# A change to a kernel

A Trainium2 kernel in raw Bass. Each change is traced through the code before it is run; then its result is given, and at the end why.

## The inputs

From the reference program:

~~~python
kernel_name = 'mk_cond_resid_d2_seqx_r4_60f772'
~~~

The reference program's inputs, by name, type and shape:

~~~text
x: float32 [4, 512, 512]
cond_2048: float32 [4, 512]
L0_cond_W_emb: float32 [512, 1024]
L0_cond_b_emb: float32 [1024]
L0_cond_g_norm: float32 [512]
L0_cond_W_qkv: float32 [512, 1536]
L0_cond_g_q: float32 [32]
L0_cond_g_k: float32 [32]
L0_cond_W_out: float32 [512, 512]
L1_cond_W_ih: float32 [512, 1536]
L1_cond_W_hh: float32 [512, 1536]
L1_cond_b_ih: float32 [1536]
L1_cond_b_hh: float32 [1536]
~~~

## The kernel

This version passes the check below. Parts that the changes do not touch are left out, as marked.

~~~python
from contextlib import ExitStack
import concourse.bass as bass
from concourse import mybir
ALU = mybir.AluOpType
ACT = mybir.ActivationFunctionType
F32 = mybir.dt.float32
F32R = mybir.dt.float32r
AX_X = mybir.AxisListType.X
P = 128
B, T, D = 4, 512, 512
HEADS = 16
DH = D // HEADS
KT = D // P
TT = T // P
G = HEADS // 4
EPS = 1e-6
BLK = P // B
QD = 32
N_TILES = G * TT
N_QUADS = G * TT
LAG = 6
ALL_TILES = B * N_TILES
ALL_QUADS = B * N_QUADS
N_SLOTS = ALL_QUADS + LAG + 1
N_BLK = T // BLK
RING = 36
HIST = 16
ENTRY = 3 * 17
GCOL = 3 * P
LEAD = 12
WAVE = 8
FETCH_LEAD = 17
ADD = 8
def attention_gru_kernel(nc, x, cond, W_emb, b_emb, g_norm, W_qkv, g_q, g_k, W_out,
                         W_ih, W_hh, b_ih, b_hh, out):
    with ExitStack() as ctx:
        def sb(name, shape):
            return ctx.enter_context(nc.sbuf_tensor(name, shape, F32))
        def sem(name):
            return ctx.enter_context(nc.semaphore(name))
        wqkv = sb("wqkv", [P, KT, 3 * D])
        whh = wqkv
        wih = sb("wih", [P, KT, 3 * D])
        wout = sb("wout", [P, KT, D])
        ident = sb("ident", [P, P])
        g_row = sb("g_row", [P, 2, 4, DH])
        condT = sb("condT", [P, KT, B])
        bembT = sb("bembT", [P, 2 * KT])
        gnT = sb("gnT", [P, KT])
        mod_all = sb("mod_all", [P, B, 2 * KT])
        b_in = sb("b_in", [P, GCOL])
        b_hid = sb("b_hid", [P, GCOL])
        x1T = sb("x1T", [P, KT, B, T])
        wemb = x1T[:].rearrange("p k b t -> p (k b t)")[:, 0:KT * 2 * D].rearrange("p (k n) -> p k n", k=KT)
        xb = sb("xb", [P, TT, D])
# ... lines 56 to 63 left out
        qk_rs = sb("qk_rs", [P, 2, 8])
        qn = sb("qn", [P, 2, 2 * P])
        norm_qk = sb("norm_qk", [P, 2, 2 * P])
# ... lines 67 to 74 left out
        out_rows = xb_flat[:, 0:D]
# ... lines 76 to 78 left out
        rT = sb("rT", [P, P])
        znT = sb("znT", [P, 2, P])
        r_pair = sb("r_pair", [P, 16, 2])
        v_pair = sb("v_pair", [P, 16, 2])
        z_trip = sb("z_trip", [P, 16, 3])
        with ExitStack() as attention_only:
            qkT = attention_only.enter_context(nc.sbuf_tensor("qkT", [P, 2, 2, T], F32))
            probs = attention_only.enter_context(nc.sbuf_tensor("probs", [P, 4, T], F32))
            probsT = attention_only.enter_context(nc.sbuf_tensor("probsT", [P, 4, TT, P], F32))
            v_sb = attention_only.enter_context(nc.sbuf_tensor("v_sb", [P, G, TT, P], F32))
            xnT = attention_only.enter_context(nc.sbuf_tensor("xnT", [P, 2, KT, T], F32))
            sq = attention_only.enter_context(nc.sbuf_tensor("sq", [P, 2, 2 * P], F32))
# ... lines 91 to 93 left out
        gi_spill = nc.dram_tensor("gi_spill", (2, B, P, GCOL), F32, kind="Internal").ap()
        ps = ctx.enter_context(nc.psum_tensor("ps", [P, 8, 512], F32))
        SC, PO, PJ, PM = (0, 1, 2, 3), 4, (5, 6), 7
        pj = lambda n: SC[n] if n < 4 else PJ[n % 2]
        X_SLOT, Y_SLOT, XN_SLOT = 2, 7, 11
        def piece_of(slot):
            b, u = divmod(slot, N_TILES)
            if not 0 <= slot < ALL_TILES:
                return None
            if b >= 1 and X_SLOT <= u < X_SLOT + KT:
                return "x", b, u - X_SLOT
            if b >= 1 and Y_SLOT <= u < Y_SLOT + KT:
                return "y", b - 1, u - Y_SLOT
            if b < B - 1 and XN_SLOT <= u < XN_SLOT + KT:
                return "xn", b + 1, u - XN_SLOT
            return None
        X_BANKS = (PO, PJ[0], PJ[1], PM)
        GI_BANKS, ROW_BANK = (6, 7), 7
        (ld_cond, ld_emb, ld_wqkv, ld_wout, ld_wih, ld_whh, ld_bias, ld_gi0, ld_gi1, ld_gi2, ld_gi3, ld_x, ld_g, st_gi, st_out) = (
            sem(n) for n in ("ld_cond", "ld_emb", "ld_wqkv", "ld_wout", "ld_wih", "ld_whh", "ld_bias", "ld_gi0", "ld_gi1", "ld_gi2", "ld_gi3",
                             "ld_x", "ld_g", "st_gi", "st_out"))
        s = {n: sem(n) for n in (
            "ident_zero", "ident_ready", "emb_done", "bemb1", "gn_ready", "pm_zero", "embT_done", "mod_ready", "gk_ready",
            "ssq_done", "rstd_done", "xr_ready", "xn_ps", "xnT_dve", "xnT_act", "x_ps",
            "xT_ready", "out_sent", "pool_waited",
            "proj_done", "sq_done", "ss_done", "recip_done", "half_ready", "norm_done", "ms_done", "qkms_done", "qkrs_done", "qn_done", "tqk_done", "qkT_ready",
# ... lines 120 to 123 left out
            "za_done", "zb_done", "na_done", "nb_done", "out_added", "rows_ps", "rows_ready")}
        def step_banks(step):
            first = 3 * (step % 2)
            return first, first + 1, first + 2
        def seed_parts(block_no, wave):
            first = (block_no * BLK + wave * WAVE) % RING
            count = min(WAVE, RING - first)
            done = wave * WAVE
            return [part for part in ((first, done, count), (0, done + count, WAVE - count)) if part[2] > 0]
        ld_gi = (ld_gi0, ld_gi1, ld_gi2, ld_gi3)
        def gi_landed(block_no, wave):
            return 16 * sum(2 * 4 * len(seed_parts(n, wave)) for n in range(block_no + 1))
        def elements(step, half):
            first = step % HIST * ENTRY + 3 + 24 * half
            return hist_flat[:, first:first + 24]
        def next_elements(step, half):
            first = (step + 1) % HIST * ENTRY + 3 + 24 * half - 1
            return hist_flat[:, first:first + 24]
        block = ctx.enter_context(nc.Block())
        @block.sync
        def _(sp):
            nat = lambda w: w.rearrange("(k p) n -> p k n", p=P)
            sp.dma_start(xb[:], x[0].rearrange("(t p) f -> p t f", p=P)).then_inc(ld_x, 16)
            sp.dma_start(wemb, nat(W_emb)).then_inc(ld_emb, 16)
            sp.wait_ge(ld_emb, 16)
            sp.dma_start(wqkv[:], nat(W_qkv)).then_inc(ld_wqkv, 16)
            for b in range(B):
                sp.wait_ge(s["xT_ready"], (b * KT + KT))
                if b < B - 1:
                    sp.dma_start(xb[:], x[b + 1].rearrange("(t p) f -> p t f", p=P)).then_inc(ld_x, 16)
            def spill(n, b):
                sp.wait_ge(s["gi_evac"], B * n + b + 1)
                if n >= 2 and b == 0:
                    for wave in range(4):
                        sp.wait_ge(ld_gi[wave], gi_landed(n - 2, wave))
                sp.dma_start(gi_spill[n % 2, b], gi_image[:, b, :]).then_inc(st_gi, 16)
            def fetch(n, wave, j):
                for first, done, count in seed_parts(n, wave):
                    rows = slice(QD * j + done, QD * j + done + count)
                    sp.dma_start(seeds[QD * j:QD * j + B, first:first + count, 0:2 * P],
                                 gi_spill[n % 2, :, rows, 0:2 * P]).then_inc(ld_gi[wave], 16)
                    sp.dma_start(seeds[QD * j + B:QD * j + 2 * B, first:first + count, 2 * P:3 * P],
                                 gi_spill[n % 2, :, rows, 2 * P:3 * P]).then_inc(ld_gi[wave], 16)
            def send_rows(m, b):
                sp.wait_ge(s["rows_ready"], KT * (m + 1))
                sp.dma_start(out[b, m * BLK:m * BLK + BLK, :], out_rows[BLK * b:BLK * b + BLK, :]).then_inc(st_out, 16)
            sp.wait_ge(s["seeds_clear"], 2)
            for b in range(B):
                spill(0, b)
            sp.wait_ge(st_gi, 16 * B)
            for wave in range(4):
                for j in range(4):
                    fetch(0, wave, j)
            spill(1, 0)
            for step in range(T):
                m, u = divmod(step, BLK)
                n, due = divmod(step + FETCH_LEAD, BLK)
                if 1 <= n < N_BLK and due < 16:
                    wave, j = divmod(due, 4)
                    if due == 0:
                        sp.wait_ge(st_gi, 16 * B * (n + 1))
                    sp.wait_ge(s["seeded"], step + 2)
                    fetch(n, wave, j)
                ahead, due = divmod(step + LEAD - 7, BLK)
                if ahead + 1 < N_BLK and due % 6 == 0 and due < 6 * B and step + LEAD - 7 >= 6:
                    spill(ahead + 1, due // 6)
                if m > 0 and 24 <= u < 24 + B:
                    send_rows(m - 1, u - 24)
            for b in range(B):
                send_rows(N_BLK - 1, b)
            sp.wait_ge(st_out, 16 * B * N_BLK)
        @block.gpsimd
        def _(pool):
            def await_on_pool(semaphore, value):
                pool.wait_ge(semaphore, value)
                pool.sem_inc(s["pool_waited"], 1)
            nc.gpsimd.memset(ident[:], 0.0).then_inc(s["ident_zero"], 1)
            pool.wait_ge(s["ident_zero"], 1)
            nc.gpsimd.affine_select(out=ident[:], in_=ident[:], compare_op=ALU.not_equal, fill=1.0, base=0,
                                    pattern=[[-1, P]], channel_multiplier=1).then_inc(s["ident_ready"], 1)
            nc.gpsimd.memset(half_neg[:], -0.5).then_inc(s["half_ready"], 1)
            def rms_of_rows(batch):
                await_on_pool(s["ssq_done"], (batch + 1))
                nc.gpsimd.tensor_scalar(ms[:], ssq[:], D * EPS, None, ALU.add).then_inc(s["ms_done"], 1)
                await_on_pool(s["ms_done"], (batch + 1))
                nc.gpsimd.tensor_tensor(rstd[:], ms[:], half_neg[:, 0:TT], ALU.pow).then_inc(s["rstd_done"], 1)
            await_on_pool(s["half_ready"], 1)
            rms_of_rows(0)
            pool.dma_start(wout[:], W_out.rearrange("(k p) n -> p k n", p=P)).then_inc(ld_wout, 16)
            pool.dma_start(wih[:], W_ih.rearrange("(k p) n -> p k n", p=P)).then_inc(ld_wih, 16)
            for j in range(4):
                quarter = slice(QD * j, QD * j + QD)
                for tile, source in ((b_in, b_ih), (b_hid, b_hh)):
                    pool.dma_start(tile[quarter, :].rearrange("p (n x) -> p n x", x=QD),
                                   source.rearrange("(n j x) -> j n x", j=4, x=QD)[j].partition_broadcast(QD)
                                   ).then_inc(ld_bias, 16)
            await_on_pool(s["gk_ready"], 1)
            for slot in range(N_SLOTS + 1):
                n, done = slot - 1, slot - LAG - 2
                if 0 <= n < ALL_TILES:
                    await_on_pool(s["ss_done"], n + 1)
                    nc.gpsimd.tensor_scalar(qk_ms[:, n % 2], qk_ss[:, n % 2], DH * EPS, None, ALU.add).then_inc(s["qkms_done"], 1)
                    await_on_pool(s["qkms_done"], n + 1)
                    nc.gpsimd.tensor_tensor(qk_rs[:, n % 2], qk_ms[:, n % 2], half_neg[:], ALU.pow).then_inc(s["qkrs_done"], 1)
                    await_on_pool(s["qkrs_done"], n + 1)
                    nc.gpsimd.tensor_tensor(norm_qk[:, n % 2].rearrange("p (h d) -> p h d", d=DH),
                                            g_row[:].rearrange("p a h d -> p (a h) d"),
                                            qk_rs[:, n % 2, :].unsqueeze(2).broadcast_to([P, 8, DH]), ALU.mult).then_inc(s["norm_done"], 1)
                    if n % N_TILES == 8 and n // N_TILES < B - 1:
                        rms_of_rows(n // N_TILES + 1)
                if 0 <= done < ALL_QUADS and done % TT == TT - 1:
                    b, g = divmod(done // TT, G)
                    await_on_pool(s["oT_ready"], b * G + g + 2)
                    await_on_pool(s["xT_ready"], b * KT + KT)
                    nc.gpsimd.tensor_tensor(xT[:, b % 2, g, :], xT[:, b % 2, g, :], oT[:, g, :], ALU.add).then_inc(s["ox_ready"], 1)
                if slot == ALL_TILES + 1:
                    await_on_pool(s["proj_done"], ALL_TILES)
                    pool.dma_start(whh[:], W_hh.rearrange("(k p) n -> p k n", p=P)).then_inc(ld_whh, 16)
            nc.gpsimd.memset(seeds[:, RING // 2:RING, 0:2 * P], 0.0).then_inc(s["seeds_clear"], 1)
        @block.tensor
        def _(pe):
            def transpose(dst, src):
                return nc.tensor.transpose(dst, src, ident[:])
            pe.wait_ge(ld_cond, 16 * (KT + 2))
            pe.wait_ge(ld_emb, 16)
            pe.wait_ge(s["pm_zero"], 1)
            for k in range(KT):
                for j in range(4):
                    last = nc.tensor.matmul(ps[QD * j:QD * j + B, PM, 0:2 * P], condT[:, k, :],
                                            wemb[:, k, :].rearrange("p (c j x) -> p c j x", c=2 * KT, j=4)[:, :, j, :],
                                            start=(k == 0), stop=(k == KT - 1), tile_position=(0, QD * j))
            last.then_inc(s["emb_done"], 1)
            pe.wait_ge(s["ident_ready"], 1)
            pe.wait_ge(s["mod_ready"], 1)
            for c in range(KT):
                for t in range(TT):
                    if c == 0:
                        pe.wait_ge(s["xr_ready"], t + 1)
                    last = transpose(ps[:, SC[c], P * t:P * t + P], xr[:, t, P * c:P * c + P])
                last.then_inc(s["xn_ps"], 1)
            for c in range(KT):
                for t in range(TT):
                    last = transpose(ps[:, X_BANKS[c], P * t:P * t + P], xb[:, t, P * c:P * c + P])
                last.then_inc(s["x_ps"], 1)
            pe.wait_ge(ld_wqkv, 16)
            def await_piece(slot):
                piece = piece_of(slot)
                if piece is not None:
                    kind, b, c = piece
                    if kind == "x":
                        pe.wait_ge(s["xT_ready"], b * KT + c + 1)
                    elif kind == "y":
                        pe.wait_ge(s["x1_ready"], b * KT + c + 1)
                    elif c % 2 == 0:
                        pe.wait_ge(s["xnT_dve"], 2 * b + c // 2 + 1)
                    else:
                        pe.wait_ge(s["xnT_act"], 2 * b + c // 2 + 1)
            def transpose_qk(i):
                if i == 0:
                    pe.wait_ge(s["xT_ready"], KT)
                else:
                    pe.wait_ge(s["qkT_ready"], i)
                await_piece(i + 1)
                pe.wait_ge(s["qn_done"], i + 1)
                for a in range(2):
                    last = transpose(ps[:, PM, P * a:P * a + P], qn[:, i % 2, P * a:P * a + P])
                last.then_inc(s["tqk_done"], 1)
            def out_projection(c, bank):
                for k in range(KT):
                    last = nc.tensor.matmul(ps[:, bank, :], wout[:, k, P * c:P * c + P], oT[:, k, :],
                                            start=(k == 0), stop=(k == KT - 1))
                last.then_inc(s["y_done"], 1)
            def run_piece(slot):
                kind, b, c = piece_of(slot)
                pe.wait_ge(s["qkT_ready"], slot - 1)
                if kind == "x":
                    for t in range(TT):
                        last = transpose(ps[:, PM, P * t:P * t + P], xb[:, t, P * c:P * c + P])
                    last.then_inc(s["x_ps"], 1)
                elif kind == "xn":
                    pe.wait_ge(s["xr_ready"], b * TT + TT)
                    for t in range(TT):
                        last = transpose(ps[:, PM, P * t:P * t + P], xr[:, t, P * c:P * c + P])
                    last.then_inc(s["xn_ps"], 1)
                else:
                    pe.wait_ge(ld_wout, 16)
                    pe.wait_ge(s["oT_ready"], b * G + G + 1)
                    out_projection(c, PM)
            for slot in range(N_SLOTS):
                n, i, m = slot, slot - 2, slot - LAG
                def transpose_rexp():
                    pe.wait_ge(s["rexp_done"], m)
                    transpose(ps[:, PJ[slot % 2], 3 * P:4 * P], rexp[:]).then_inc(s["rtr_done"], 1)
                def project(k):
                    b, tile = divmod(n, N_TILES)
                    g, t = divmod(tile, TT)
                    return nc.tensor.matmul(ps[:, pj(n), 0:3 * P], xnT[:, b % 2, k, P * t:P * t + P],
                                            wqkv[:, k, :].rearrange("p (a g n) -> p a g n", a=3, g=G)[:, :, g, :],
                                            start=(k == 0), stop=(k == KT - 1))
                if 0 <= m - 1 and (i < ALL_TILES or m == ALL_QUADS):
                    transpose_rexp()
                if 0 <= m < ALL_QUADS:
# ... lines 326 to 328 left out
                    for hh in range(4):
# ... lines 330 to 336 left out
                        nc.tensor.matmul(ps[:, SC[hh], :], qkT[head, g % 2, 0, P * q:P * q + P], qkT[head, g % 2, 1, :],
                                         start=True, stop=True, tile_position=(DH * hh, 0)).then_inc(s["s_done"], 1)
                        if hh == 0 and i >= ALL_TILES:
                            transpose_rexp()
# ... lines 341 to 353 left out
                                start=(kc == 0), stop=(kc == TT - 1), tile_position=(0, QD * hh))
                    last.then_inc(s["pv_done"], 1)
                if n < ALL_TILES:
                    if n % N_TILES == 0:
                        pe.wait_ge(s["xnT_dve"], 2 * (n // N_TILES) + 2)
                        pe.wait_ge(s["xnT_act"], 2 * (n // N_TILES) + 2)
                    if n >= 6:
# ... lines 361 to 382 left out
            for c in range(KT):
                out_projection(c, SC[c])
            pe.wait_ge(ld_wih, 16)
            pe.wait_ge(ld_whh, 16)
            def gi_piece(k, gates, b, block_no, bank):
                first, width = (0, 2 * P) if gates == GATES_RZ else (2 * P, P)
                for j in range(4):
                    last = nc.tensor.matmul(ps[QD * j:QD * j + QD, bank, first:first + width],
                                            x1T[:, k, b, BLK * block_no:BLK * block_no + BLK],
                                            gate_cols(wih[:, k, :], gates, j), start=(k == 0), stop=(k == KT - 1),
                                            tile_position=(0, QD * j))
                return last
            GATES_RZ, GATE_N = slice(0, 2), 2
            PIECES = [[(k, GATES_RZ)] for k in range(KT)] + [[(0, GATE_N), (1, GATE_N)], [(2, GATE_N), (3, GATE_N)]]
            def hidden_side(bank, gates, chunks, step, half):
                for k in (2 * half, 2 * half + 1):
                    first = step % HIST * ENTRY + 3 * (1 + B * k) + 1
                    for j in range(4):
                        weights = whh[:, k, :].rearrange("p (g c j x) -> p g c j x", c=KT, j=4, x=QD)[:, gates, chunks, j, :]
                        last = nc.tensor.matmul(ps[QD * j:QD * j + B, bank, 0:P],
                                                hist_flat[:, first:first + 3 * B - 2:3], weights,
                                                start=False, stop=False, skip_group_check=True, tile_position=(0, QD * j))
                return last
            R_GATE, ZN_GATES = 0, slice(1, 3)
            ALL_CHUNKS, CHUNKS_A, CHUNKS_B = slice(0, 4), slice(0, 2), slice(2, 4)
# ... lines 408 to 420 left out
            def rows_of_block(m, c):
                for b in range(B):
                    last = nc.tensor.matmul(ps[BLK * b:BLK * b + BLK, ROW_BANK, P * c:P * c + P],
                                            x1T[:, c, b, BLK * m:BLK * m + BLK], ident[:], start=True, stop=True,
                                            tile_position=(0, BLK * b))
                return last
            for step in range(T):
# ... lines 428 to 440 left out
                if n < N_BLK and q < 6 * B and step + LEAD >= 12:
                    b, i = divmod(q, 6)
                    if i == 0:
                        pe.wait_ge(s["gi_evac"], B * n + b - 1)
                        if b == 1 and n >= 3:
                            pe.wait_ge(s["rows_ready"], KT * (n - 2))
                    for k, gates in PIECES[i]:
                        last = gi_piece(k, gates, b, n, GI_BANKS[b % 2])
                    if i == 5:
                        last.then_inc(s["gi_done"], 1)
                if m > 0 and 15 <= u < 15 + KT:
                    if u == 15:
                        pe.wait_ge(s["out_added"], BLK // ADD * m)
                        if m + 1 == N_BLK:
                            pe.wait_ge(s["rows_ready"], KT * (m - 1))
                        else:
                            pe.wait_ge(s["gi_evac"], B * (m + 2))
                    rows_of_block(m - 1, u - 15).then_inc(s["rows_ps"], 1)
            pe.wait_ge(s["out_added"], T // ADD)
            pe.wait_ge(s["rows_ready"], KT * (N_BLK - 1))
            for c in range(KT):
                rows_of_block(N_BLK - 1, c).then_inc(s["rows_ps"], 1)
        @block.scalar
        def _(act):
            for k in range(KT):
                act.dma_start(condT[:, k, :], cond[:, P * k:P * k + P].rearrange("b p -> p b"),
                             allow_slow_non_contiguous=True).then_inc(ld_cond, 16)
            act.dma_start(bembT[:], b_emb.rearrange("(k p) -> p k", p=P), allow_slow_non_contiguous=True).then_inc(ld_cond, 16)
            act.dma_start(gnT[:], g_norm.rearrange("(k p) -> p k", p=P), allow_slow_non_contiguous=True).then_inc(ld_cond, 16)
            for hh in range(4):
                act.dma_start(g_row[:, 0, hh, :], g_q.partition_broadcast(P)).then_inc(ld_g, 16)
                act.dma_start(g_row[:, 1, hh, :], g_k.partition_broadcast(P)).then_inc(ld_g, 16)
            def sum_squares(part):
                for t in part:
                    last = nc.scalar.activation(xr[:, t, :], xb[:, t, :], ACT.Square, accum_out=ssq[:, t:t + 1])
                if part[-1] == TT - 1:
                    last.then_inc(s["ssq_done"], 1)
            act.wait_ge(ld_x, 16)
            sum_squares(range(TT))
            act.wait_ge(ld_g, 128)
            nc.scalar.mul(g_row[:, 1], g_row[:, 1], DH ** 0.5).then_inc(s["gk_ready"], 1)
            def scaled_rows(b, c, bank):
                act.wait_ge(s["xn_ps"], b * KT + c + 1)
                nc.scalar.activation(xnT[:, b % 2, c, :], ps[:, bank, :], ACT.Identity,
                                     bias=mod_all[:, b, KT + c:KT + c + 1],
                                     scale=mod_all[:, b, c:c + 1]).then_inc(s["xnT_act"], 1)
            def raw_rows(b, c, bank):
                act.wait_ge(s["x_ps"], b * KT + c + 1)
                if b >= 2 and c == 0:
                    act.wait_ge(s["x1_ready"], (b - 1) * KT)
                nc.scalar.activation(xT[:, b % 2, c, :], ps[:, bank, :], ACT.Copy).then_inc(s["xT_ready"], 1)
            act.wait_ge(s["mod_ready"], 1)
            for c in (1, 3):
                scaled_rows(0, c, SC[c])
            for c in range(KT):
                raw_rows(0, c, X_BANKS[c])
            for slot in range(N_SLOTS):
                j, i, m = slot - 1, slot - 2, slot - LAG
                if 0 <= j < ALL_TILES:
# ... lines 500 to 514 left out
                def evacuate_qk(i):
                    g, t = divmod(i, TT)
                    act.wait_ge(s["tqk_done"], i + 1)
                    nc.scalar.activation(qkT[:, g % 2, :, P * t:P * t + P],
                                         ps[:, PM, 0:2 * P].rearrange("p (a t) -> p a t", a=2),
                                         ACT.Copy).then_inc(s["qkT_ready"], 1)
# ... lines 521 to 540 left out
                if b < B - 1 and u in (7, 8):
                    act.wait_ge(ld_x, 16 * (b + 2))
                    sum_squares((0, 1) if u == 7 else (2, 3))
            def seed(step):
                r_bank, zna_bank, znb_bank = step_banks(step)
                nc.scalar.activation(ps[:, r_bank, 0:P], seeds[:, step % RING, 0:P], ACT.Copy)
                nc.scalar.activation(ps[:, zna_bank:znb_bank + 1, 0:P].rearrange("p h (g n) -> p h g n", g=2),
                                     seeds[:, step % RING, P:3 * P].rearrange("p (g h n) -> p h g n", g=2, h=2),
                                     ACT.Copy).then_inc(s["seeded"], 1)
            def copy_rows(c):
                nc.scalar.activation(out_rows[:, P * c:P * c + P], ps[:, ROW_BANK, P * c:P * c + P],
                                     ACT.Copy).then_inc(s["rows_ready"], 1)
            act.wait_ge(s["banks_open"], 1)
            act.wait_ge(s["pairs_ready"], 1)
# ... lines 555 to 557 left out
            for step in range(T):
# ... lines 559 to 562 left out
                for half, names in ((0, ("znaT_ready", "za_done", "va_done", "na_done")),
# ... lines 564 to 567 left out
                                         ACT.Sigmoid).then_inc(s[z_name], 1)
                    act.wait_ge(s[v_name], step + 1)
                    nc.scalar.activation(elements(step, half).rearrange("p (e s) -> p e s", s=3)[:, :, 0:3:2],
                                         v_pair[:, 8 * half:8 * half + 8, 1].unsqueeze(2).broadcast_to([P, 8, 2]),
                                         ACT.Tanh).then_inc(s[n_name], 1)
                if step + 2 < T:
                    if (step + 2) % WAVE == 0:
                        wave = (step + 2) // WAVE % 4
                        act.wait_ge(ld_gi[wave], gi_landed((step + 2) // BLK, wave))
                    seed(step + 2)
                if m > 0 and 20 <= u < 20 + KT:
                    c = u - 20
                    if c == 0:
                        act.wait_ge(st_out, 16 * B * (m - 1))
                    act.wait_ge(s["rows_ps"], KT * (m - 1) + KT)
                    copy_rows(c)
            act.wait_ge(st_out, 16 * B * (N_BLK - 1))
            for c in range(KT):
                act.wait_ge(s["rows_ps"], KT * N_BLK)
                copy_rows(c)
        @block.vector
        def _(dve):
            dve.sem_inc(s["oT_ready"], 1)
            def over_rms(batch, part):
                dve.wait_ge(s["rstd_done"], (batch + 1))
                for t in part:
                    nc.vector.tensor_scalar(xr[:, t, :], xb[:, t, :], rstd[:, t:t + 1], None, ALU.mult).then_inc(s["xr_ready"], 1)
            nc.vector.memset(ps[:, PM, :], 0.0).then_inc(s["pm_zero"], 1)
            dve.wait_ge(s["ident_ready"], 1)
            dve.wait_ge(ld_cond, 16 * (KT + 2))
            nc.vector.tensor_scalar_add(bembT[:, 0:KT], bembT[:, 0:KT], 1.0).then_inc(s["bemb1"], 1)
            nc.vector.tensor_scalar_mul(gnT[:], gnT[:], D ** 0.5).then_inc(s["gn_ready"], 1)
            over_rms(0, range(TT))
            dve.wait_ge(s["emb_done"], 1)
            nc.vector.transpose(embT, ps[:, PM, 0:2 * P]).then_inc(s["embT_done"], 1)
            dve.wait_ge(s["embT_done"], 1)
            dve.wait_ge(s["bemb1"], 1)
            dve.wait_ge(s["gn_ready"], 1)
            for c in range(KT):
                nc.vector.tensor_scalar(mod_all[:, :, c], embT[:, QD * c:QD * c + B], bembT[:, c:c + 1], gnT[:, c:c + 1],
                                        ALU.add, ALU.mult)
                last = nc.vector.tensor_scalar(mod_all[:, :, KT + c], embT[:, QD * (KT + c):QD * (KT + c) + B],
                                               bembT[:, KT + c:KT + c + 1], None, ALU.add)
            last.then_inc(s["mod_ready"], 1)
            dve.wait_ge(s["mod_ready"], 1)
            def scaled_rows(b, c, bank):
                dve.wait_ge(s["xn_ps"], b * KT + c + 1)
                nc.vector.tensor_scalar(xnT[:, b % 2, c, :], ps[:, bank, :], mod_all[:, b, c:c + 1],
                                        mod_all[:, b, KT + c:KT + c + 1], ALU.mult, ALU.add).then_inc(s["xnT_dve"], 1)
            def residual(b, c, bank):
                dve.wait_ge(s["ox_ready"], b * KT + c + 1)
                dve.wait_ge(s["y_done"], b * KT + c + 1)
                nc.vector.tensor_tensor(x1T[:, c, b, :], ps[:, bank, :], xT[:, b % 2, c, :], ALU.add).then_inc(s["x1_ready"], 1)
            for c in (0, 2):
                scaled_rows(0, c, SC[c])
            def over_qk_rms(j):
                dve.wait_ge(s["norm_done"], j + 1)
                if j >= 2:
                    dve.wait_ge(s["tqk_done"], j - 1)
                nc.vector.tensor_tensor(qn[:, j % 2, :], ps[:, pj(j), 0:2 * P], norm_qk[:, j % 2, :], ALU.mult).then_inc(s["qn_done"], 1)
            for slot in range(N_SLOTS):
                j, m = slot - 1, slot - LAG
# ... lines 630 to 642 left out
                if 0 <= m < ALL_QUADS:
                    for hh in range(4):
                        dve.wait_ge(s["s_done"], 4 * m + hh + 1)
                        nc.vector.reduce_max(negmax[:, m % 2, hh:hh + 1], ps[:, SC[hh], :], AX_X,
                                             negate=True).then_inc(s["max_done"], 1)
                    for hh in (0, 1):
                        dve.wait_ge(s["pt_done"], 4 * m + hh + 1)
                        nc.vector.tensor_copy(probsT[:, hh, :, :].rearrange("p k q -> p (k q)"),
                                              ps[:, SC[hh], :]).then_inc(s["ptev_dve"], 1)
                    dve.wait_ge(s["exp_done"], 4 * m + 4)
                    nc.vector.reciprocal(recip[:], sums[:, m % 2, :]).then_inc(s["recip_done"], 1)
                if LAG <= slot and j < ALL_TILES:
                    over_qk_rms(j)
                if 0 <= m < ALL_QUADS:
# ... lines 657 to 659 left out
                    nc.vector.tensor_copy(rexp[:].rearrange("p (h d) -> p h d", d=DH),
                                          recip[:].unsqueeze(2).broadcast_to([P, 4, DH])).then_inc(s["rexp_done"], 1)
                if 0 <= m - 1 < ALL_QUADS and (m - 1) % TT == TT - 1:
                    b, g = divmod((m - 1) // TT, G)
                    dve.wait_ge(s["pv_done"], m)
                    dve.wait_ge(s["r_ready"], m)
                    if b > 0:
                        dve.wait_ge(s["ox_ready"], b * KT)
                        dve.wait_ge(s["y_done"], b * KT)
                    nc.vector.tensor_tensor(oT[:, g, :], ps[:, PO, :], rT_sb[:, g % 2, :], ALU.mult).then_inc(s["oT_ready"], 1)
                b, u = divmod(slot, N_TILES)
                if b < B - 1 and u in (9, 10):
                    over_rms(b + 1, (0, 1) if u == 9 else (2, 3))
            nc.vector.memset(seeds[:, 0:RING // 2, 0:2 * P], 0.0)
            dve.wait_ge(ld_bias, 16 * 8)
            nc.vector.tensor_copy(seeds[:, :, 2 * P:3 * P],
                                  b_hid[:, 2 * P:3 * P].unsqueeze(1).broadcast_to([P, RING, P])
                                  ).then_inc(s["seeds_clear"], 1)
            for c in range(KT):
                residual(B - 1, c, SC[c])
            dve.wait_ge(ld_bias, 16 * 8)
            nc.vector.tensor_tensor(b_in[:, 0:2 * P], b_in[:, 0:2 * P], b_hid[:, 0:2 * P], ALU.add).then_inc(s["bias_ready"], 1)
            nc.vector.memset(r_pair[:], 0.0)
            nc.vector.memset(z_trip[:, :, 0], 0.0)
# ... lines 684 to 690 left out
            def evacuate_gi(n, b):
                dve.wait_ge(s["gi_done"], B * n + b + 1)
                if n > 0 and b == 0:
                    dve.wait_ge(st_gi, 16 * B * n)
                nc.vector.tensor_tensor(gi_image[:, b, :], ps[:, GI_BANKS[b % 2], 0:GCOL], b_in[:],
                                        ALU.add).then_inc(s["gi_evac"], 1)
            def add_out(first):
                at = first % HIST
                entries = (at + 1) % HIST
                x1_part = x1T[:].rearrange("p c b t -> p (c b) t")[:, :, first:first + ADD]
                if entries + ADD <= HIST:
                    pieces = ((0, ADD, entries),)
                else:
                    pieces = ((0, HIST - entries, entries), (HIST - entries, ADD, 0))
                for lo, hi, entry in pieces:
                    h_part = hist[:, entry:entry + hi - lo, 1:17, 1].rearrange("p t e -> p e t")
                    last = nc.vector.tensor_tensor(x1_part[:, :, lo:hi], x1_part[:, :, lo:hi], h_part, ALU.add)
                last.then_inc(s["out_added"], 1)
# ... lines 709 to 711 left out
            for step in range(T):
                m, u = divmod(step, BLK)
                r_bank, zna_bank, znb_bank = step_banks(step)
                def transpose_zn(half, bank):
                    return nc.vector.transpose(
                        znT[:, half, :].rearrange("p (r k b s) -> p k r s b", r=4, k=4, b=B, s=2), ps[:, bank, 0:P])
                def candidate(half):
                    first = 16 * half
                    return nc.vector.tensor_tensor_scan(
                        v_pair[:].rearrange("p e s -> p (e s)")[:, first:first + 16],
                        r_pair[:].rearrange("p e s -> p (e s)")[:, first:first + 16],
                        znT[:, half, 16:32], 0.0, ALU.mult, ALU.add)
                def new_state(half):
                    return nc.vector.tensor_tensor_scan(
                        next_elements(step, half), z_trip[:].rearrange("p e s -> p (e s)")[:, 24 * half:24 * half + 24],
                        elements(step, half), 0.0, ALU.mult, ALU.add)
# ... lines 728 to 754 left out
_INS = ["x", "cond_2048", "L0_cond_W_emb", "L0_cond_b_emb", "L0_cond_g_norm", "L0_cond_W_qkv", "L0_cond_g_q",
        "L0_cond_g_k", "L0_cond_W_out", "L1_cond_W_ih", "L1_cond_W_hh", "L1_cond_b_ih", "L1_cond_b_hh"]
def kernel(**inputs):
# ... lines 758 to 763 left out
    for name in _INS:
        a = _np.ascontiguousarray(inputs[name])
        arrays[f"in_{name}"] = a
        args.append(nc.dram_tensor(f"in_{name}", a.shape, _mybir.dt.from_np(a.dtype), kind="ExternalInput").ap())
    args.append(nc.dram_tensor("out_0", (B, T, D), F32, kind="ExternalOutput").ap())
# ... lines 769 to 772 left out
~~~

## The check

Each version is built for the chip and then run in the instruction-level simulator with its race detector on. The run must end, and the outputs must be finite and agree with the reference within bounds. A version can fail by a data race, a semaphore race, a deadlock, NaN or inf, wrong values, a read of memory that it has not written, or a refusal by the build. The simulator fills memory that was never written with NaN and refuses most reads of bytes that still belong to an earlier tile. The race detector takes semaphore waits and drains, with what follows from them, as order. Queue order serves between TensorE's matmuls and transposes, except in the row-tile case below; on another engine it does not order a compute instruction's write after an earlier compute instruction's read, whatever the distance. It also counts as data races, when nothing orders them, two engines on one PSUM bank and 32-partition quadrant, reads included; two matmuls from different row tiles of one tiling mode into one bank and quadrant; and two Pool instructions in which different Q7 cores both read or both write the same 16 partitions, the cores being counted from each operand's start partition. A wait on an engine's compute instruction covers its earlier compute instructions. Most reads of SBUF or PSUM bytes last written under another tensor's name are refused, padding included.

## Change 1, to the kernel above

~~~diff
--- before.py
+++ after.py
@@ -43,7 +43,8 @@
         wih = sb("wih", [P, KT, 3 * D])
         wout = sb("wout", [P, KT, D])
         ident = sb("ident", [P, P])
-        g_row = sb("g_row", [P, 2, 4, DH])
+        g_row = sb("g_row", [P, 2, DH])
+        vectors = sb("vectors", [P, P])
         condT = sb("condT", [P, KT, B])
         bembT = sb("bembT", [P, 2 * KT])
         gnT = sb("gnT", [P, KT])
@@ -79,7 +80,6 @@
         rT = sb("rT", [P, P])
         znT = sb("znT", [P, 2, P])
         r_pair = sb("r_pair", [P, 16, 2])
-        v_pair = sb("v_pair", [P, 16, 2])
         z_trip = sb("z_trip", [P, 16, 3])
         with ExitStack() as attention_only:
             qkT = attention_only.enter_context(nc.sbuf_tensor("qkT", [P, 2, 2, T], F32))
@@ -108,12 +108,14 @@
                 return "xn", b + 1, u - XN_SLOT
             return None
         X_BANKS = (PO, PJ[0], PJ[1], PM)
+        EMB_BANK, VECTORS_BANK = SC[3], SC[2]
+        N_COND, N_BEMB, N_GN = B * KT, 2 * KT, KT
         GI_BANKS, ROW_BANK = (6, 7), 7
-        (ld_cond, ld_emb, ld_wqkv, ld_wout, ld_wih, ld_whh, ld_bias, ld_gi0, ld_gi1, ld_gi2, ld_gi3, ld_x, ld_g, st_gi, st_out) = (
-            sem(n) for n in ("ld_cond", "ld_emb", "ld_wqkv", "ld_wout", "ld_wih", "ld_whh", "ld_bias", "ld_gi0", "ld_gi1", "ld_gi2", "ld_gi3",
+        (ld_cond, ld_emb0, ld_emb1, ld_emb2, ld_emb3, ld_wqkv_first, ld_wqkv_rest, ld_x_first, ld_wout, ld_wih, ld_whh, ld_bias, ld_gi0, ld_gi1, ld_gi2, ld_gi3, ld_x, ld_g, st_gi, st_out) = (
+            sem(n) for n in ("ld_cond", "ld_emb0", "ld_emb1", "ld_emb2", "ld_emb3", "ld_wqkv_first", "ld_wqkv_rest", "ld_x_first", "ld_wout", "ld_wih", "ld_whh", "ld_bias", "ld_gi0", "ld_gi1", "ld_gi2", "ld_gi3",
                              "ld_x", "ld_g", "st_gi", "st_out"))
         s = {n: sem(n) for n in (
-            "ident_zero", "ident_ready", "emb_done", "bemb1", "gn_ready", "pm_zero", "embT_done", "mod_ready", "gk_ready",
+            "ident_zero", "ident_ready", "vectors_ps", "cond_ready", "emb_done", "bank_zero", "embT_done", "mod_sum", "mod_ready", "gk_ready",
             "ssq_done", "rstd_done", "xr_ready", "xn_ps", "xnT_dve", "xnT_act", "x_ps",
             "xT_ready", "out_sent", "pool_waited",
             "proj_done", "sq_done", "ss_done", "recip_done", "half_ready", "norm_done", "ms_done", "qkms_done", "qkrs_done", "qn_done", "tqk_done", "qkT_ready",
@@ -125,12 +127,15 @@
         def step_banks(step):
             first = 3 * (step % 2)
             return first, first + 1, first + 2
+        def arguments(step, half):
+            return ps[:, step_banks(step)[1 + half], 2 * P:2 * P + 16]
         def seed_parts(block_no, wave):
             first = (block_no * BLK + wave * WAVE) % RING
             count = min(WAVE, RING - first)
             done = wave * WAVE
             return [part for part in ((first, done, count), (0, done + count, WAVE - count)) if part[2] > 0]
         ld_gi = (ld_gi0, ld_gi1, ld_gi2, ld_gi3)
+        ld_emb = (ld_emb0, ld_emb1, ld_emb2, ld_emb3)
         def gi_landed(block_no, wave):
             return 16 * sum(2 * 4 * len(seed_parts(n, wave)) for n in range(block_no + 1))
         def elements(step, half):
@@ -143,12 +148,27 @@
         @block.sync
         def _(sp):
             nat = lambda w: w.rearrange("(k p) n -> p k n", p=P)
-            sp.dma_start(xb[:], x[0].rearrange("(t p) f -> p t f", p=P)).then_inc(ld_x, 16)
-            sp.dma_start(wemb, nat(W_emb)).then_inc(ld_emb, 16)
-            sp.wait_ge(ld_emb, 16)
-            sp.dma_start(wqkv[:], nat(W_qkv)).then_inc(ld_wqkv, 16)
+            x_rows = x[0].rearrange("(t p) f -> p t f", p=P)
+            sp.dma_start(xb[:, 0:2, :], x_rows[:, 0:2, :]).then_inc(ld_x_first, 16)
+            sp.dma_start(xb[:, 2:4, :], x_rows[:, 2:4, :]).then_inc(ld_x, 16)
+            for k in range(KT):
+                sp.dma_start(wemb[:, k, :], W_emb[P * k:P * k + P, :]).then_inc(ld_emb[k], 16)
+            for a in range(3):
+                sp.dma_start(wqkv[:, :, D * a:D * a + P], nat(W_qkv)[:, :, D * a:D * a + P]).then_inc(ld_wqkv_first, 16)
+            for a in range(3):
+                sp.dma_start(wqkv[:, :, D * a + P:D * a + D], nat(W_qkv)[:, :, D * a + P:D * a + D]).then_inc(ld_wqkv_rest, 16)
+            sp.wait_ge(ld_wqkv_rest, 48)
+            sp.dma_start(wout[:], nat(W_out)).then_inc(ld_wout, 16)
+            sp.dma_start(wih[:], nat(W_ih)).then_inc(ld_wih, 16)
+            for j in range(4):
+                quarter = slice(QD * j, QD * j + QD)
+                for tile, source in ((b_in, b_ih), (b_hid, b_hh)):
+                    sp.dma_start(tile[quarter, :].rearrange("p (n x) -> p n x", x=QD),
+                                 source.rearrange("(n j x) -> j n x", j=4, x=QD)[j].partition_broadcast(QD)
+                                 ).then_inc(ld_bias, 16)
             for b in range(B):
                 sp.wait_ge(s["xT_ready"], (b * KT + KT))
+                sp.wait_ge(s["xr_ready"], b * TT + TT)
                 if b < B - 1:
                     sp.dma_start(xb[:], x[b + 1].rearrange("(t p) f -> p t f", p=P)).then_inc(ld_x, 16)
             def spill(n, b):
@@ -189,9 +209,9 @@
                     spill(ahead + 1, due // 6)
                 if m > 0 and 24 <= u < 24 + B:
                     send_rows(m - 1, u - 24)
-            for b in range(B):
-                send_rows(N_BLK - 1, b)
-            sp.wait_ge(st_out, 16 * B * N_BLK)
+            sp.wait_ge(s["rows_ready"], KT * N_BLK)
+            sp.dma_start(out[:, T - BLK:T, :], out_rows).then_inc(st_out, 16)
+            sp.wait_ge(st_out, 16 * B * (N_BLK - 1) + 16)
         @block.gpsimd
         def _(pool):
             def await_on_pool(semaphore, value):
@@ -209,14 +229,6 @@
                 nc.gpsimd.tensor_tensor(rstd[:], ms[:], half_neg[:, 0:TT], ALU.pow).then_inc(s["rstd_done"], 1)
             await_on_pool(s["half_ready"], 1)
             rms_of_rows(0)
-            pool.dma_start(wout[:], W_out.rearrange("(k p) n -> p k n", p=P)).then_inc(ld_wout, 16)
-            pool.dma_start(wih[:], W_ih.rearrange("(k p) n -> p k n", p=P)).then_inc(ld_wih, 16)
-            for j in range(4):
-                quarter = slice(QD * j, QD * j + QD)
-                for tile, source in ((b_in, b_ih), (b_hid, b_hh)):
-                    pool.dma_start(tile[quarter, :].rearrange("p (n x) -> p n x", x=QD),
-                                   source.rearrange("(n j x) -> j n x", j=4, x=QD)[j].partition_broadcast(QD)
-                                   ).then_inc(ld_bias, 16)
             await_on_pool(s["gk_ready"], 1)
             for slot in range(N_SLOTS + 1):
                 n, done = slot - 1, slot - LAG - 2
@@ -226,9 +238,10 @@
                     await_on_pool(s["qkms_done"], n + 1)
                     nc.gpsimd.tensor_tensor(qk_rs[:, n % 2], qk_ms[:, n % 2], half_neg[:], ALU.pow).then_inc(s["qkrs_done"], 1)
                     await_on_pool(s["qkrs_done"], n + 1)
-                    nc.gpsimd.tensor_tensor(norm_qk[:, n % 2].rearrange("p (h d) -> p h d", d=DH),
-                                            g_row[:].rearrange("p a h d -> p (a h) d"),
-                                            qk_rs[:, n % 2, :].unsqueeze(2).broadcast_to([P, 8, DH]), ALU.mult).then_inc(s["norm_done"], 1)
+                    nc.gpsimd.tensor_tensor(norm_qk[:, n % 2].rearrange("p (a h d) -> p a h d", a=2, d=DH),
+                                            g_row[:].unsqueeze(2).broadcast_to([P, 2, 4, DH]),
+                                            qk_rs[:, n % 2, :].rearrange("p (a h) -> p a h", a=2).unsqueeze(3).broadcast_to([P, 2, 4, DH]),
+                                            ALU.mult).then_inc(s["norm_done"], 1)
                     if n % N_TILES == 8 and n // N_TILES < B - 1:
                         rms_of_rows(n // N_TILES + 1)
                 if 0 <= done < ALL_QUADS and done % TT == TT - 1:
@@ -244,28 +257,34 @@
         def _(pe):
             def transpose(dst, src):
                 return nc.tensor.transpose(dst, src, ident[:])
-            pe.wait_ge(ld_cond, 16 * (KT + 2))
-            pe.wait_ge(ld_emb, 16)
-            pe.wait_ge(s["pm_zero"], 1)
+            pe.wait_ge(ld_cond, 16 * 3)
+            pe.wait_ge(s["ident_ready"], 1)
+            rows = N_COND + N_BEMB + N_GN
+            nc.tensor.transpose(ps[:, VECTORS_BANK, 0:rows], vectors[0:rows, :], ident[0:rows, 0:rows]).then_inc(s["vectors_ps"], 1)
+            pe.wait_ge(ld_x, 16)
+            pe.wait_ge(ld_x_first, 16)
+            for c in range(KT):
+                for t in range(TT):
+                    last = transpose(ps[:, X_BANKS[c], P * t:P * t + P], xb[:, t, P * c:P * c + P])
+                last.then_inc(s["x_ps"], 1)
+            pe.wait_ge(s["cond_ready"], 1)
+            pe.wait_ge(s["bank_zero"], 1)
             for k in range(KT):
+                pe.wait_ge(ld_emb[k], 16)
                 for j in range(4):
-                    last = nc.tensor.matmul(ps[QD * j:QD * j + B, PM, 0:2 * P], condT[:, k, :],
+                    last = nc.tensor.matmul(ps[QD * j:QD * j + B, EMB_BANK, 0:2 * P], condT[:, k, :],
                                             wemb[:, k, :].rearrange("p (c j x) -> p c j x", c=2 * KT, j=4)[:, :, j, :],
                                             start=(k == 0), stop=(k == KT - 1), tile_position=(0, QD * j))
             last.then_inc(s["emb_done"], 1)
-            pe.wait_ge(s["ident_ready"], 1)
-            pe.wait_ge(s["mod_ready"], 1)
             for c in range(KT):
+                if SC[c] == EMB_BANK:
+                    pe.wait_ge(s["embT_done"], 1)
                 for t in range(TT):
                     if c == 0:
                         pe.wait_ge(s["xr_ready"], t + 1)
                     last = transpose(ps[:, SC[c], P * t:P * t + P], xr[:, t, P * c:P * c + P])
                 last.then_inc(s["xn_ps"], 1)
-            for c in range(KT):
-                for t in range(TT):
-                    last = transpose(ps[:, X_BANKS[c], P * t:P * t + P], xb[:, t, P * c:P * c + P])
-                last.then_inc(s["x_ps"], 1)
-            pe.wait_ge(ld_wqkv, 16)
+            pe.wait_ge(ld_wqkv_first, 48)
             def await_piece(slot):
                 piece = piece_of(slot)
                 if piece is not None:
@@ -354,6 +373,8 @@
                                 start=(kc == 0), stop=(kc == TT - 1), tile_position=(0, QD * hh))
                     last.then_inc(s["pv_done"], 1)
                 if n < ALL_TILES:
+                    if n == TT:
+                        pe.wait_ge(ld_wqkv_rest, 48)
                     if n % N_TILES == 0:
                         pe.wait_ge(s["xnT_dve"], 2 * (n // N_TILES) + 2)
                         pe.wait_ge(s["xnT_act"], 2 * (n // N_TILES) + 2)
@@ -462,22 +483,21 @@
                 rows_of_block(N_BLK - 1, c).then_inc(s["rows_ps"], 1)
         @block.scalar
         def _(act):
-            for k in range(KT):
-                act.dma_start(condT[:, k, :], cond[:, P * k:P * k + P].rearrange("b p -> p b"),
-                             allow_slow_non_contiguous=True).then_inc(ld_cond, 16)
-            act.dma_start(bembT[:], b_emb.rearrange("(k p) -> p k", p=P), allow_slow_non_contiguous=True).then_inc(ld_cond, 16)
-            act.dma_start(gnT[:], g_norm.rearrange("(k p) -> p k", p=P), allow_slow_non_contiguous=True).then_inc(ld_cond, 16)
-            for hh in range(4):
-                act.dma_start(g_row[:, 0, hh, :], g_q.partition_broadcast(P)).then_inc(ld_g, 16)
-                act.dma_start(g_row[:, 1, hh, :], g_k.partition_broadcast(P)).then_inc(ld_g, 16)
+            act.dma_start(vectors[0:N_COND, :], cond.rearrange("b (k p) -> (b k) p", p=P)).then_inc(ld_cond, 16)
+            act.dma_start(vectors[N_COND:N_COND + N_BEMB, :], b_emb.rearrange("(c p) -> c p", p=P)).then_inc(ld_cond, 16)
+            act.dma_start(vectors[N_COND + N_BEMB:N_COND + N_BEMB + N_GN, :], g_norm.rearrange("(c p) -> c p", p=P)).then_inc(ld_cond, 16)
+            act.dma_start(g_row[:, 0, :], g_q.partition_broadcast(P)).then_inc(ld_g, 16)
+            act.dma_start(g_row[:, 1, :], g_k.partition_broadcast(P)).then_inc(ld_g, 16)
             def sum_squares(part):
                 for t in part:
                     last = nc.scalar.activation(xr[:, t, :], xb[:, t, :], ACT.Square, accum_out=ssq[:, t:t + 1])
                 if part[-1] == TT - 1:
                     last.then_inc(s["ssq_done"], 1)
+            act.wait_ge(ld_x_first, 16)
+            sum_squares((0, 1))
             act.wait_ge(ld_x, 16)
-            sum_squares(range(TT))
-            act.wait_ge(ld_g, 128)
+            sum_squares((2, 3))
+            act.wait_ge(ld_g, 32)
             nc.scalar.mul(g_row[:, 1], g_row[:, 1], DH ** 0.5).then_inc(s["gk_ready"], 1)
             def scaled_rows(b, c, bank):
                 act.wait_ge(s["xn_ps"], b * KT + c + 1)
@@ -489,11 +509,11 @@
                 if b >= 2 and c == 0:
                     act.wait_ge(s["x1_ready"], (b - 1) * KT)
                 nc.scalar.activation(xT[:, b % 2, c, :], ps[:, bank, :], ACT.Copy).then_inc(s["xT_ready"], 1)
+            for c in range(KT):
+                raw_rows(0, c, X_BANKS[c])
             act.wait_ge(s["mod_ready"], 1)
             for c in (1, 3):
                 scaled_rows(0, c, SC[c])
-            for c in range(KT):
-                raw_rows(0, c, X_BANKS[c])
             for slot in range(N_SLOTS):
                 j, i, m = slot - 1, slot - 2, slot - LAG
                 if 0 <= j < ALL_TILES:
@@ -568,7 +588,7 @@
                                          ACT.Sigmoid).then_inc(s[z_name], 1)
                     act.wait_ge(s[v_name], step + 1)
                     nc.scalar.activation(elements(step, half).rearrange("p (e s) -> p e s", s=3)[:, :, 0:3:2],
-                                         v_pair[:, 8 * half:8 * half + 8, 1].unsqueeze(2).broadcast_to([P, 8, 2]),
+                                         arguments(step, half)[:, 1:16:2].unsqueeze(2).broadcast_to([P, 8, 2]),
                                          ACT.Tanh).then_inc(s[n_name], 1)
                 if step + 2 < T:
                     if (step + 2) % WAVE == 0:
@@ -592,23 +612,23 @@
                 dve.wait_ge(s["rstd_done"], (batch + 1))
                 for t in part:
                     nc.vector.tensor_scalar(xr[:, t, :], xb[:, t, :], rstd[:, t:t + 1], None, ALU.mult).then_inc(s["xr_ready"], 1)
-            nc.vector.memset(ps[:, PM, :], 0.0).then_inc(s["pm_zero"], 1)
-            dve.wait_ge(s["ident_ready"], 1)
-            dve.wait_ge(ld_cond, 16 * (KT + 2))
-            nc.vector.tensor_scalar_add(bembT[:, 0:KT], bembT[:, 0:KT], 1.0).then_inc(s["bemb1"], 1)
-            nc.vector.tensor_scalar_mul(gnT[:], gnT[:], D ** 0.5).then_inc(s["gn_ready"], 1)
+            nc.vector.memset(ps[:, EMB_BANK, 0:2 * P], 0.0).then_inc(s["bank_zero"], 1)
+            dve.wait_ge(s["vectors_ps"], 1)
+            nc.vector.tensor_copy(condT[:], ps[:, VECTORS_BANK, 0:N_COND].rearrange("p (b k) -> p k b", k=KT))
+            nc.vector.tensor_scalar(bembT[:, 0:KT], ps[:, VECTORS_BANK, N_COND:N_COND + KT], 1.0, None, ALU.add)
+            nc.vector.tensor_copy(bembT[:, KT:2 * KT], ps[:, VECTORS_BANK, N_COND + KT:N_COND + N_BEMB])
+            nc.vector.tensor_scalar(gnT[:], ps[:, VECTORS_BANK, N_COND + N_BEMB:N_COND + N_BEMB + N_GN], D ** 0.5, None,
+                                    ALU.mult).then_inc(s["cond_ready"], 1)
             over_rms(0, range(TT))
             dve.wait_ge(s["emb_done"], 1)
-            nc.vector.transpose(embT, ps[:, PM, 0:2 * P]).then_inc(s["embT_done"], 1)
+            nc.vector.transpose(embT, ps[:, EMB_BANK, 0:2 * P]).then_inc(s["embT_done"], 1)
             dve.wait_ge(s["embT_done"], 1)
-            dve.wait_ge(s["bemb1"], 1)
-            dve.wait_ge(s["gn_ready"], 1)
-            for c in range(KT):
-                nc.vector.tensor_scalar(mod_all[:, :, c], embT[:, QD * c:QD * c + B], bembT[:, c:c + 1], gnT[:, c:c + 1],
-                                        ALU.add, ALU.mult)
-                last = nc.vector.tensor_scalar(mod_all[:, :, KT + c], embT[:, QD * (KT + c):QD * (KT + c) + B],
-                                               bembT[:, KT + c:KT + c + 1], None, ALU.add)
-            last.then_inc(s["mod_ready"], 1)
+            dve.wait_ge(s["cond_ready"], 1)
+            nc.vector.tensor_tensor(mod_all[:].rearrange("p b c -> p c b"), embT.rearrange("p (c x) -> p c x", x=QD)[:, :, 0:B],
+                                    bembT[:].unsqueeze(2).broadcast_to([P, 2 * KT, B]), ALU.add).then_inc(s["mod_sum"], 1)
+            dve.wait_ge(s["mod_sum"], 1)
+            nc.vector.tensor_tensor(mod_all[:, :, 0:KT], mod_all[:, :, 0:KT], gnT[:].unsqueeze(1).broadcast_to([P, B, KT]),
+                                    ALU.mult).then_inc(s["mod_ready"], 1)
             dve.wait_ge(s["mod_ready"], 1)
             def scaled_rows(b, c, bank):
                 dve.wait_ge(s["xn_ps"], b * KT + c + 1)
@@ -718,7 +738,7 @@
                 def candidate(half):
                     first = 16 * half
                     return nc.vector.tensor_tensor_scan(
-                        v_pair[:].rearrange("p e s -> p (e s)")[:, first:first + 16],
+                        arguments(step, half),
                         r_pair[:].rearrange("p e s -> p (e s)")[:, first:first + 16],
                         znT[:, half, 16:32], 0.0, ALU.mult, ALU.add)
                 def new_state(half):
~~~

### Trace

1. The hunks in order.
 - SBUF: `g_row` shrinks to [P, 2, DH]. `vectors` [P, P] is added and `v_pair` is dropped (+512, -768 and -128 bytes per partition).
 - Constants: `EMB_BANK` = 3, `VECTORS_BANK` = 2, and row counts 16, 8, 4. `ld_emb`, `ld_wqkv` and `ld_x` are split, and several `s` names are swapped.
 - `arguments(step, half)`: PSUM columns 256:272 of the zn banks.
 - SP: split loads, the wout/wih/bias loads moved from Pool, an extra `xr_ready` wait, and one final store.
 - Pool: those DMAs leave, and `norm_qk` uses 4-axis operands.
 - PE: a 28-row transpose, x transposes first, the embedding in bank 3, and a late `ld_wqkv_rest` wait.
 - ACT: three vector loads, two g loads, split `sum_squares`, `raw_rows` before `scaled_rows`, and Tanh from PSUM.
 - DVE: bank 3 memset, evacuation of the vectors, two-op modulation, and a scan into PSUM.

2. Vectors. Three DMAs write rows 0:16, 16:24 and 24:28. PE waits `ld_cond` at 16 * 3, the full total, so no partial count passes. Rows 0..27 are all written under the name `vectors`, and `ident[0:28, 0:28]` matches K = 28. Output is `ps[:, 2, 0:28]`. Column b*4+k is cond[b, 128k+p], and `"p (b k) -> p k b"` gives `condT[p, k, b]`, as before. Columns 16..19 get +1.0, 20..23 are copied, and 24..27 are scaled by sqrt(512). All are single-PSUM-input DVE ops; legal.

3. Is the 28-row transpose a different row tile from later full-height writes to bank 2? The next PE write there is the `xn` transpose c = 2, after `xr_ready`. DVE raises that after waiting `vectors_ps` and reading the bank. The order goes through semaphores, so queue order is not needed.

4. Embedding bank. DVE zeroes `ps[:, 3, 0:256]` and raises `bank_zero`; PE waits for it and `cond_ready`, then `ld_emb[k]` for each k. Each of the four semaphores has one DMA. Matmuls write 4 rows of each quadrant, the memset covers the rest, and DVE reads 0:256 after `emb_done`. Could PE write bank 3 during that read? `if SC[c] == EMB_BANK: pe.wait_ge(s["embT_done"], 1)` guards c = 3, while c = 0..2 use banks 0..2. Closed. `embT` is defined in left-out lines, so whether its bytes overlap the now-earlier `xT` writes cannot be seen.

5. Modulation. The sum is embT[:, 32c+b] + bembT[:, c] into mod_all[p, b, c], for c = 0..7. DVE waits `mod_sum` before the in-place product with gnT over c = 0..3. This equals the old (emb + bemb + 1) * gn. The Trainium skill warns that the VectorE drain does not make a same-engine read safe; here both dependent reads have waits (`cond_ready`, `embT_done`, `mod_sum`).

6. x transposes first. PE waits both `ld_x` 16 and `ld_x_first` 16, then writes banks 4..7. ACT's `raw_rows(0, c)` waits x_ps c+1. First reuse: slot 2 `transpose_qk(0)` writes bank 7 after `xT_ready` 4, and slot 4 projects into bank 5 after that same wait. Closed. Slots 0..3 project into banks 0..3 only after `xnT_dve` 2 and `xnT_act` 2, so the reversed ACT order takes no protection away from these banks.

7. Does the new order let SP overwrite `xb` too early? `xT_ready` 4 no longer implies that DVE has scaled the rows. The added wait `xr_ready, b*TT+TT` is 4 at b = 0, 8 at b = 1 and 16 at b = 3, where `over_rms` has run 16 times. ACT's Square reads precede `ssq_done`, hence `xr_ready`. `ld_x` is 16 from the second half and 32 after batch 1; ACT's loop waits 16*(0+2) = 32. It agrees, and no later increment can reach the early wait of 16.

8. Start-up cycle? ACT loads, squares and waits `ld_g` (two DMAs, 32), then `x_ps`. PE needs only loads and `ident_ready` for `x_ps`. DVE raises `cond_ready` before `over_rms`, and PE raises `emb_done` before needing `xr_ready`. Pool needs `ssq_done`, then `gk_ready`. No cycle.

9. W_qkv. The first three DMAs load columns 0:128 of each D-wide part, which is g = 0 in `(a g n)`. Tiles n = 0..3 have g = 0; n = 4 = TT is g = 1 and waits 48 on `ld_wqkv_rest` first. Later tiles follow that wait on PE. Some project call sites are left out, but at slot 4 m is -2, so the quad branch has not begun. `whh` overwrites after `proj_done` at ALL_TILES.

10. Moved loads. `wout`, `wih` and the biases go out on SP after `ld_wqkv_rest` 48. Their consumers still wait `ld_wout` 16, `ld_wih` 16 and `ld_bias` 128, with eight bias DMAs. Nothing needed by those loads depends on SP later.

11. `norm_qk`. Output [P, 2, 4, 32]; g_row repeats over h with step 0; qk_rs repeats over d. That is three free dims. The Trainium skill on VectorE operand state speaks of three 3-D patterns, and the SBUF page counts partitions apart from the element steps, so three free dims fit. Values match the former (a h) d. All operands start at partition 0, so every core stays on its own lanes.

12. `arguments`. For step 0 the zn banks are 1, 2; step 1 has 4, 5; step 511 has 4, 5. DVE writes columns 256:272, fp32, after transposing that bank, whose PE work is then over. ACT waits `s[v_name]` at step+1 and reads odd columns, all written by the 16-element scan. Seeds and matmuls use columns 0:128.

13. Can two engines meet in those banks? Tanh half 0 reads zna, and DVE then works on znb: different banks. PE for step+1 is in the other triple. `seed(step + 2)` returns to this triple on ACT after both Tanh waits, hence after both scans, and PE follows `seeded`. Does ACT's seed need a wait after its own Tanh read? Columns 0:128 and 256:272 are disjoint. DVE's rewrite at step+2 comes through `seeded`, raised after the Tanh reads. Lines 684-690 and 728-754 are left out, so any leftover `v_pair` there is not visible.

14. Final store. `rows_ready` 64 means all four copies; partition 32b+t maps to out[b, 480+t]. Final count is 16*4*15+16 = 976, with 60 earlier stores plus one. Shapes are [4, 32, 512] against [128, 512], equal in elements and order. Whether the builder wants equal shapes the Trainium skill does not say; this stays a residual risk.

15. No fault follows from the printed lines. The riskiest new access is the scan result in a PSUM bank shared with the next seeds, closed by `act.wait_ge(s[v_name], step + 1)` ahead of `seed(step + 2)`. Leftover doubt is the final store's shapes and the hidden placement of `embT`. The forecast is a pass.

Verdict before the run: it passes the check (chance of passing: 76 in 100).

### Result

The version passed the check. It also gave the right result on a Trainium2 chip.

## Why change 1 passed

A near version failed with a data race:

~~~text
RaceCondition: Single-core race (core 0)
WRITE(xb) without proper synchronization with prior op READ(xb) which is DVE instruction #6, but this WRITE is only synchronized with DVE instructions through #0. The current op is SDMA packets on HWDGE queue of SP (qSPDynamicHW) engines 0,1,2,3,4,5,6,7,8,9,10,11,12,13,14,15 (#22 on engine 0).
[cut]
~~~

From that version to this one:

~~~diff
--- before.py
+++ after.py
@@ -169,4 +169,5 @@
             for b in range(B):
                 sp.wait_ge(s["xT_ready"], (b * KT + KT))
+                sp.wait_ge(s["xr_ready"], b * TT + TT)
                 if b < B - 1:
                     sp.dma_start(xb[:], x[b + 1].rearrange("(t p) f -> p t f", p=P)).then_inc(ld_x, 16)
~~~

The change most easily breaks at the first reload of `xb`. Before it, PE ran the x transposes after `pe.wait_ge(s["mod_ready"], 1)` and after the `xn` transposes, which wait on `xr_ready`. So `xT_ready` at 4 also implied that DVE had finished `over_rms(0, range(TT))`, which reads `xb`.

The change moves the x transposes to the front of PE and `raw_rows` ahead of `scaled_rows` on ACT. `xT_ready` then needs only the loads, `ident_ready`, the transposes of `vectors` and x on PE and ACT's own earlier work, and says nothing of DVE. The line that restores the order is `sp.wait_ge(s["xr_ready"], b * TT + TT)`: 4 at b = 0, one increment per scaled tile.

The near version differs only by that line, and its message reports an SP-queue WRITE of `xb` not ordered after a DVE READ of `xb`. The pair is likely the load of `x[1]` against one of the `tensor_scalar` reads in `over_rms(0, ...)`; the message gives only instruction numbers.

The deciding rule comes from the message and the check: the overwrite must be ordered by semaphores after the earlier read. For later batches the `xn` pieces already wait `xr_ready` on PE before the x pieces run, so b = 0 is the trip that needs the line.

The trace in hindsight. The forecast was right. Step 7 decided it: it asked whether `xT_ready` still covers DVE's reads and closed on the added `xr_ready` wait, the very line the near version lacks.

Step 7 has one false count: "`over_rms` has run 16 times". It is called 7 times, once for batch 0 and twice for each of three later batches; `xr_ready` gets 16 increments.

Step 15 named the PSUM scan as the riskiest access; the near version broke at `xb`. Steps 12 and 13 rest partly on left-out recurrence lines, and step 11 carries a VectorE page over to a Pool instruction. The run settles the open doubts: the final store's shapes build, `embT`'s placement is sound, and no `v_pair` use remains.

To carry over. When work is moved earlier so that a semaphore fires sooner, list what its old position also implied, and check that each buffer reload waits for every engine still reading that buffer.
